# A change to a kernel

A Trainium2 kernel in raw Bass. Each change is traced through the code before it is run; then its result is given, and at the end why.

## The inputs

From the reference program:

~~~python
kernel_name = 'mk_gnn_preln_d2_gnn_r8_4f386d'
_drawn_inputs = setup_inputs
def setup_inputs(seed: int=0):
    np.random.seed(seed)
    _w = jnp.asarray
    def _rec_inputs():
        import jax
        import jax.numpy as jnp
        _gk = jax.random.key(seed)
        x = -0.0005121 + 1.001 * jax.random.normal(jax.random.fold_in(_gk, 1), (12500, 32), jnp.float32)
        src = jax.random.randint(jax.random.fold_in(_gk, 2), (400000,), 0, 12500, jnp.int32)
        dst = jax.random.randint(jax.random.fold_in(_gk, 3), (400000,), 0, 12500, jnp.int32)
        _o = jnp.argsort(dst, stable=True)
        src = src[_o]
        dst = dst[_o]
        edge_attr_32 = -9.77346e-05 + 0.999888 * jax.random.normal(jax.random.fold_in(_gk, 12), (400000, 32), jnp.float32)
        node_vec1 = jax.random.uniform(jax.random.fold_in(_gk, 13), (12500, 1), jnp.float32, 0.0, 0.999991)
        node_vec1_n2 = jax.random.uniform(jax.random.fold_in(_gk, 14), (12500, 1), jnp.float32, 0.0, 0.999991)
        return (x, src, dst, edge_attr_32, node_vec1, node_vec1_n2)
    x, src, dst, edge_attr_32, node_vec1, node_vec1_n2 = _rec_inputs()
    def _L0_gnn_setup():
        import jax, jax.numpy as jnp
        import numpy as np
        N_NODES = 12500
        N_EDGES = 200000
        D_FEAT = 32
        key = jax.random.key(seed)
        k1, k2, k3, k4, k5 = jax.random.split(key, 5)
        src_feats = jax.random.normal(k1, (N_NODES, D_FEAT), dtype=jnp.float32)
        cj = jax.random.uniform(k2, (N_NODES, 1), dtype=jnp.float32)
        ci = jax.random.uniform(k3, (N_NODES, 1), dtype=jnp.float32)
        src_idx = jax.random.randint(k4, (N_EDGES,), 0, N_NODES, dtype=jnp.int32)
        dst_idx = jax.random.randint(k5, (N_EDGES,), 0, N_NODES, dtype=jnp.int32)
        return {'src_feats': src_feats, 'cj': cj, 'ci': ci, 'src_idx': src_idx, 'dst_idx': dst_idx}
    _L0_gnn_all = _L0_gnn_setup()
    _L0_gnn_in = {k: v for k, v in _L0_gnn_all.items() if k in ()}
    del _L0_gnn_all
    def _L1_gnn_setup():
        import jax, jax.numpy as jnp
        import numpy as np
        N_NODES = 6250
        N_EDGES = 200000
        D_FEAT = 32
        key = jax.random.key(seed)
        k1, k2, k3, k4 = jax.random.split(key, 4)
        node_feat = jax.random.normal(k1, (N_NODES, D_FEAT), dtype=jnp.float32)
        edge_feat = jax.random.normal(k2, (N_EDGES, D_FEAT), dtype=jnp.float32)
        eps = jnp.zeros((1,), dtype=jnp.float32)
        src = jax.random.randint(k3, (N_EDGES,), 0, N_NODES, dtype=jnp.int64)
        dst = jax.random.randint(k4, (N_EDGES,), 0, N_NODES, dtype=jnp.int64)
        return {'node_feat': node_feat, 'edge_feat': edge_feat, 'eps': eps, 'src': src, 'dst': dst}
    _L1_gnn_all = _L1_gnn_setup()
    _L1_gnn_in = {k: v for k, v in _L1_gnn_all.items() if k in ('eps',)}
    del _L1_gnn_all
    return {'x': x, 'src': src, 'dst': dst, 'edge_attr_32': edge_attr_32, 'node_vec1': node_vec1, 'node_vec1_n2': node_vec1_n2, 'L1_gnn_eps': _L1_gnn_in['eps']}
def setup_inputs(seed=0):
    import zlib
    import numpy as np
    out = dict(_drawn_inputs(seed))
    spreads = {}
    factors = {}
    for name, (base, spread) in spreads.items():
        noise = np.random.default_rng([zlib.crc32(name.encode()), seed]).standard_normal(out[name].shape)
        drawn = base * np.exp(spread * noise) if base else spread * noise
        out[name] = jnp.asarray(drawn.astype(out[name].dtype))
    for name, factor in factors.items():
        out[name] = (out[name] * factor).astype(out[name].dtype)
    return out
~~~

## The kernel

This version passes the check below. Parts that the changes do not touch are left out, as marked.

~~~python
import concourse.bass as bass
from concourse import mybir
from contextlib import ExitStack
F32 = mybir.dt.float32
I32 = mybir.dt.int32
F16 = mybir.dt.float16
BF16 = mybir.dt.bfloat16
ALU = mybir.AluOpType
ACT = mybir.ActivationFunctionType
AX = mybir.AxisListType.X
LN_EPS = 1e-5
def gnn_two_layers(nc, x, src, dst, edge_attr, node_vec1, node_vec1_n2, eps, out):
    N, F = x.shape
    E = src.shape[0]
    P = 128
    J = 25
    UNITS = E // (P * J)
    SORTED = 3
    PLAIN = 2
    PER = SORTED + PLAIN
    BATCHES = UNITS // PER
# ... lines 22 to 25 left out
    NP = 125
    C = N // NP
    CHUNKS = 4
    CC = C // CHUNKS
    assert N == NP * C and C == CHUNKS * CC
    BUCKETS = C // 2
    TILES = 2 * BUCKETS
    CAP = 2 * P
    SLOTS = TILES * P
    GROUP = 10
    HALF = GROUP // 2
    GROUPS = TILES // GROUP
    assert TILES == GROUPS * GROUP and GROUPS % 2 == 0 and GROUP % 2 == 0
    S = 3
    WIDE = S * F
    WS = 128
    WA = 320
    WT = 224
    UP = WA - WT
    Q = P // F
    QN = (P // Q) * C
# ... lines 47 to 61 left out
    SIDE = 19
    HIGH, LOW = 0, 1
    DIRECTS = 2 * SIDE
    PJ = PLAIN * J
    MID = PJ - DIRECTS
    SUB = 5
    CUTS = (0, 5, 10, 15, 19)
    SIDE_STEPS = len(CUTS) - 1
    SUBS = 2 * SIDE_STEPS
# ... lines 71 to 102 left out
    x_v = x.rearrange("(p c) f -> p c f", c=C)
    out_v = out.rearrange("(p c) f -> p c f", c=C)
    cj_v = node_vec1.rearrange("(p c) o -> p (c o)", c=C)
    ci_v = node_vec1_n2.rearrange("(p c) o -> p (c o)", c=C)
    table0 = nc.dram_tensor("table0", (N, WIDE), BF16, kind="Internal").ap()
# ... lines 108 to 113 stand in the diff
    words = nc.dram_tensor("words", (BATCHES + SPARE, P * PJ), F32, kind="Internal").ap()
    ordered = nc.dram_tensor("ordered", (BATCHES + SPARE, P * PJ), F32, kind="Internal").ap()
# ... lines 116 to 119 left out
    records_b = records[0:BATCHES * SLOTS, :].rearrange("(b p t) w -> b p (t w)", p=P, t=TILES)
    ctx = ExitStack()
    with ctx:
        def sb(name, shape, dt=F32):
            return ctx.enter_context(nc.sbuf_tensor(name, shape, dt))
        def pb(name, shape, dt=F32):
            return ctx.enter_context(nc.psum_tensor(name, shape, dt))
        def sem(name):
            return ctx.enter_context(nc.semaphore(name))
        ident = sb("ident", [P, P])
        ident16 = sb("ident16", [P, P], F16)
        before = sb("before", [P, P], F16)
# ... lines 132 to 139 left out
        row_key = sb("row_key", [NP, 2])
# ... lines 141 to 154 left out
        centered_room = sb("centered", [P, C * F])
# ... lines 156 to 199 left out
        attr = room[:, PLAIN * J * F:2 * PLAIN * J * F].rearrange("p (k j f) -> p k j f", k=PLAIN, j=J)
# ... lines 201 to 203 left out
        record16 = record[:].rearrange("p h t w -> p (h t w)").bitcast(F16).rearrange("p (h t w) -> p h t w", h=2, t=TILES)
# ... lines 205 to 207 left out
        message = sb("message", [P, PLAIN, J, WIDE], BF16)
        GE = GROUP * P
        SIZES = [2 * 2 * GE, 2 * GROUP * WA, MESSAGES * GROUP * WIDE, 2 * GE]
        arena = sb("arena", [P, sum(SIZES)], BF16)
        starts = [sum(SIZES[0:k]) for k in range(len(SIZES))]
        src_onehot = arena[0:NP, 0:SIZES[0]].rearrange("p (k o e) -> p k o e", k=2, o=2)
# ... lines 214 to 218 left out
        key_row = arena[0:NP, starts[3]:starts[3] + SIZES[3]].bitcast(F16).rearrange("p (k e) -> p k e", k=2)
        PIECE = CC * F
        pieces = arena[:, 0:2 * 11 * PIECE].bitcast(F32).rearrange("p (k c f) -> p k c f", c=CC, f=F)
        assert sum(SIZES) >= 2 * 11 * PIECE
        nodes = [pieces[:, k, :, :] for k in range(CHUNKS)]
        product = [pieces[0:NP, k, :, :] for k in range(CHUNKS)]
        squares = [pieces[0:NP, CHUNKS + k, :, :] for k in range(CHUNKS)]
# ... lines 226 to 231 stand in the diff
        row_room = row_order[:].rearrange("p b e -> p (b e)")
        set_left = row_room[:, 0:WIDTH]
# ... lines 234 to 273 left out
        BANK = 512
        key_rows = [pb(f"key_rows{k}", [P, 2 * BANK], F16) for k in range(2)]
# ... lines 276 to 307 left out
        record_loaded = per_layer_half("record_loaded")
        plain_loaded = per_half("plain_loaded")
        gathered = per_layer_half("gathered")
        table_stored = per_layer("table_stored")
        scatters_begun = sem("scatters_begun")
        gathers_begun = sem("gathers_begun")
        loads_begun = sem("loads_begun")
        consts_ready = sem("consts_ready")
        ln_eps_ready = sem("ln_eps_ready")
        pool_steps = sem("pool_steps")
        ident_ready = sem("ident_ready")
# ... lines 319 to 344 left out
        parts_ready = sem("parts_ready")
        nodes_ready = sem("nodes_ready")
        result_ready = sem("result_ready")
# ... lines 348 to 353 stand in the diff
        dst_onehot_ready = per_layer("dst_onehot_ready")
        dst_paused = per_layer("dst_paused")
# ... lines 356 to 375 left out
        direct_copied_keys = sem("direct_copied_keys")
# ... lines 377 to 394 left out
        far_gathered = per_layer("far_gathered")
        far_steps = per_layer("far_steps")
        far_sum = sem("far_sum")
        far_first = sem("far_first")
        far_left = sem("far_left")
        far_second = sem("far_second")
        far_message = sem("far_message")
        far_key_ready = per_layer("far_key_ready")
        far_onehot = per_layer("far_onehot")
        far_agg = per_layer("far_agg")
# ... lines 405 to 426 left out
        def is_first(b):
            return isinstance(b, int) and b == 0
# ... lines 429 to 450 left out
        def after(b, h, u):
            return b + 1, 1 - h, u + h
        def at_least(eng, semaphore, value):
            if not isinstance(value, int) or value > 0:
                eng.wait_ge(semaphore, value)
# ... lines 456 to 482 left out
        def _(sp):
            def sp_at_least(semaphore, value):
                if not isinstance(value, int) or value > 0:
                    sp.wait_ge(semaphore, value)
                    sp.sem_inc(loads_begun, 1)
            def load_src_sorted(b, h):
                sp.dma_start(src_sorted[:, h, :].rearrange("p (v j) -> p v j", j=J),
                             src_b[bass.ds(b, 1), :, 0:SORTED, :].rearrange("o p v j -> (o p) v j")).then_inc(src_sorted_loaded[h], 16)
            def load_stage(b, h):
                for v in range(SORTED):
                    sp.dma_start(stage[:, h, v * J:(v + 1) * J, 0:F],
                                 attr_b[bass.ds(b, 1), :, v, :, :].rearrange("o p j f -> (o p) j f")).then_inc(stage_loaded[h], 16)
            def fill(b, h):
                sp.dma_start(records_b[bass.ds(b, 1), :, :].rearrange("o p (k n) -> (o p) k n", k=TILES // PAD),
                             pad[:].rearrange("p t w -> p (t w)").unsqueeze(1).to_broadcast([P, TILES // PAD, PAD * ROW])).then_inc(padded[h], 16)
            def load_record(l, b, h):
                sp.dma_start(record[:, h, :, :].rearrange("p t w -> p (t w)"),
                             records_b[bass.ds(b, 1), :, :].rearrange("o p n -> (o p) n")).then_inc(record_loaded[l][h], 16)
            load_src_sorted(0, 0)
            sp.dma_start(dst_first[:], dst.rearrange("(s n) -> s n", n=P * J)[:, 0:2]).then_inc(first_loaded, 16)
            sp.dma_start(dst_all[:, 0:PER, :], dst_pv[:, 0:PER, :]).then_inc(dst0_loaded, 16)
# ... lines 504 to 506 left out
            for k in range(CHUNKS):
                sp.dma_start(xs[:, chunk(k), :], x_v[:, chunk(k), :]).then_inc(x_loaded[k], 16)
            sp.dma_start(cj[:], cj_v).then_inc(small_loaded, 16)
            sp.dma_start(ci[:], ci_v).then_inc(small_loaded, 16)
            sp.dma_start(eps_in[:], eps.partition_broadcast(NP)).then_inc(small_loaded, 16)
            sp.dma_start(dst_all[:, PER:UNITS, :], dst_pv[:, PER:UNITS, :]).then_inc(dst_loaded, 16)
# ... lines 513 to 515 left out
            sp.dma_start(src_plain[:, 0, :].rearrange("p (v j) -> p v j", j=J),
                         src_b[BATCHES - 1, :, SORTED:PER, :]).then_inc(direct_loaded, 16)
# ... lines 518 to 520 left out
            def load_set(nth):
                sp.wait_ge(words_out, 16 * (nth + 2))
                sp.sem_inc(loads_begun, 1)
                sp.dma_start(set_left, words_rows[bass.ds(nth * P, P), :]).then_inc(set_loaded, 16)
            def step0(b, h, u, q, i):
                left = left_after(b)
                if left >= 2:
                    sp_at_least(scans_ready, b + 1)
                    load_src_sorted(b + 2, h)
# ... lines 530 to 541 stand in the diff
                    load_set(q + 2)
                if sorts_ahead(b) and i == 0:
                    sp.wait_ge(set_steps, SET_STEPS * (q + 2))
                    sp.sem_inc(loads_begun, 1)
                    sp.dma_start(ordered_rows[bass.ds((q + 1) * P, P), :], set_left).then_inc(words_out, 16)
                    sp.wait_ge(words_out, 16 * (q + 4))
                    sp.sem_inc(loads_begun, 1)
                    sp.dma_start(row_words, ordered_v[:, bass.ds((q + 1) * SET, SET), :]).then_inc(words_loaded, 16)
            over_fours(sp, step0)
            def load_far(l, s):
                sp.dma_start(src_plain[:, 0, 0:J], src_v[bass.ds(s, 1), :, :].rearrange("o p j -> (o p) j")).then_inc(far_loaded[l], 16)
                sp.dma_start(dst_far[:], dst_v[bass.ds(s, 1), :, :].rearrange("o p j -> (o p) j")).then_inc(far_loaded[l], 16)
                if l == 1:
                    sp.dma_start(attr[:, 0, :, :].rearrange("p j f -> p (j f)"),
                                 attr_v[bass.ds(s, 1), :, :].rearrange("o p n -> (o p) n")).then_inc(far_loaded[l], 16)
# ... lines 557 to 562 left out
            for k in range(PLAIN):
                sp_at_least(gathered[0][k], gathered_by(0, BATCHES - 1, k))
            far_loads(0)
            sp_at_least(wide_picked, DIRECTS * (BATCHES - 1))
            for k in range(CHUNKS):
                sp.dma_start(xs[:, chunk(k), :], x_v[:, chunk(k), :]).then_inc(x_loaded[k], 16)
            def load_plain(b, k):
# ... lines 570 to 576 stand in the diff
                load_plain(0, k)
            load_record(1, 1, 1)
            def step1(b, h, u):
                left = left_after(b)
                if left >= 1:
                    for k in range(PLAIN):
                        sp_at_least(plain_message, 2 * b + k + 1)
# ... lines 584 to 592 left out
            for k in range(CHUNKS):
                sp_at_least(result_ready, k + 1)
                sp.dma_start(out_v[NP // 2:NP, chunk(k), :], xs[NP // 2:NP, chunk(k), :]).then_inc(out_stored, 16)
            sp.wait_ge(out_stored, 32 * CHUNKS)
        @block.gpsimd
        def _(pool):
# ... lines 599 to 629 left out
                pool.memset(least_word[:, q:q + 1], float(groups.start * GROUP_WORDS)).then_inc(bounds_ready, 1)
                pool.memset(beyond_word[:, q:q + 1], float(groups.stop * GROUP_WORDS)).then_inc(bounds_ready, 1)
            pool.iota(members[:], pattern=[[1, MEMBERS]], base=0, channel_multiplier=0,
                      allow_small_or_imprecise_dtypes=True).then_inc(bounds_ready, 1)
            def gather_mid(h):
                pool.sem_inc(gathers_begun, 1)
                for j in range(MID):
                    pool.indirect_dma_start(
                        mid_message[:, j, :], None, table0,
                        bass.IndirectOffsetOnAxis(ap=mid_src[:, h, j:j + 1], axis=0)).then_inc(gathered[0][0], 16)
            def gather(l, k, tiles, landed, indices):
                pool.sem_inc(gathers_begun, 1)
                for j in tiles:
                    pool.indirect_dma_start(
                        message[:, k, j, :] if l == 0 else rows[:, k, j, :], None, table0 if l == 0 else table1,
                        bass.IndirectOffsetOnAxis(ap=indices[:, j:j + 1], axis=0)).then_inc(landed, 16)
            def scatter(b, h, u):
                at_least(pool, ranked, b)
                pool.wait_ge(stage_loaded[h], 16 * SORTED * u)
                pool.wait_ge(padded[h], 16 * u)
                pool.sem_inc(scatters_begun, 1)
# ... lines 651 to 656 left out
            def step0(b, h, u):
# ... lines 658 to 662 left out
                if is_last(b):
# ... lines 664 to 666 left out
                    pool.wait_ge(direct_done, DIRECTS * b)
# ... lines 668 to 675 left out
            with pool.If(any_beyond(pool) > 0):
                pool.wait_ge(plain_done[0], BATCHES + 1)
# ... lines 678 to 698 left out
        def _(act):
# ... lines 700 to 711 left out
            def table_part1(l, k):
                act.wait_ge(table_ready, l * CHUNKS + k + 1)
                nc.scalar.activation(parts[:, chunk(k), 0:F], centered[:, chunk(k), :], ACT.Copy).then_inc(part1_ready, 1)
            def store_table(l, k):
                if l == 0:
                    act.wait_ge(parts_ready, k + 1)
# ... lines 718 to 721 left out
            def clear_acc(l):
# ... lines 723 to 726 left out
                nc.scalar.activation(acc[:], zero[:, 0:1].to_broadcast([P, ACC]), ACT.Copy).then_inc(acc_zeroed, 1)
            for l in range(LAYERS):
# ... lines 729 to 741 left out
                def copy_keys(b, h, u, g):
                    nth = GROUPS * b + g
                    for k in range(2):
                        act.wait_ge(key_rows_ready[l], 2 * nth + k + 1)
                        if k == 0:
# ... lines 747 to 752 stand in the diff
                    for k in range(2):
                        act.wait_ge(candidates_ready[l], 2 * nth + k + 1)
                        nc.scalar.activation(
                            sorted_message[:, (2 * h + g) % MESSAGES, k * HALF:(k + 1) * HALF, :],
                            candidates[k][:, 0:HALF * WIDE].rearrange("p (t w) -> p t w", t=HALF), ACT.Copy).then_inc(message_ready[l], 1)
# ... lines 758 to 764 left out
                def second_part(b, h, u, g):
                    act.wait_ge(left_ready, GROUPS * b + g + 1)
                    nc.scalar.activation(sorted_message[:, (2 * h + g) % MESSAGES, :, F:2 * F], summed[:, (2 * h + g) % MESSAGES, :, :],
                                         ACT.Copy).then_inc(second_ready, 1)
                def copy_plain(b, k):
# ... lines 770 to 775 left out
                    nc.scalar.activation(plain_sums[:, k, :], plain_agg[k], ACT.Copy).then_inc(plain_copied[l], 1)
                def copy_pair(b):
                    act.wait_ge(direct_done, DIRECTS * (b + 1))
                    at_least(act, plain_joined_ready[0], b)
                    nc.scalar.activation(pair_sums, pair_agg, ACT.Copy).then_inc(plain_copied[0], 1)
                def copy_sorted(b, h):
                    act.wait_ge(sorted_done[l], GROUPS * (b + 1))
                    at_least(act, sorted_joined_ready[l], b)
                    nc.scalar.activation(sorted_sums[:], sorted_agg[h][0:WIDE, 0:WA], ACT.Copy).then_inc(sorted_copied[l], 1)
# ... lines 785 to 790 left out
                act.wait_ge(parts_ready, (l + 1) * CHUNKS)
                if l == 0:
                    act.wait_ge(direct_keyed, 1)
                    act.dma_start(words_v[:, 0:BATCHES, :], row_order[:]).then_inc(words_out, 16)
                    act.dma_start(words_v[:, BATCHES:BATCHES + SPARE, :], row_order[:, 0:SPARE, :]).then_inc(words_out, 16)
# ... lines 796 to 801 left out
                def copy_direct_keys(b, s):
                    act.wait_ge(direct_turned, SUBS * b + s + 1)
                    at_least(act, wide_ready, PAIRS * b + PAIRS_BY[max(s - 1, 0)])
                    n = len(STEPS[s][1]) * P
                    nc.scalar.activation(direct_row[:, s % 2, 0:n], key_rows[s % 2][0:NP, 0:n], ACT.Copy).then_inc(direct_copied_keys, 1)
# ... lines 807 to 813 left out
                def mid_onehots(b, q):
                    some = slice(q * MID // 4, (q + 1) * MID // 4)
                    act.wait_ge(mid_distances_ready, MID // 2 * b + -(-(q + 1) * MID // 8))
# ... lines 817 to 828 left out
                def copy_wide(b, h, n):
                    side, r = TILE_OF[n]
                    act.wait_ge(wide_picked, DIRECTS * b + n + 1)
                    at_least(act, direct_done, DIRECTS * b + n - 3)
                    for m in range(MEMBERS):
                        last = nc.scalar.activation(direct_message[n % DB][:, m * WIDE:(m + 1) * WIDE], candidates[n % 2][:, m * WIDE:(m + 1) * WIDE],
                                                    ACT.Copy, scale=member_is[:, h, side, r if side == HIGH else SIDE - 1 - r, m:m + 1])
# ... lines 836 to 847 stand in the diff
                            copy_direct_keys(b, g - 7)
                        if g + 2 < GROUPS:
# ... lines 850 to 854 left out
                    if not is_last(b):
                        act.wait_ge(rows_sorted, b + 1)
                        for n in range(DIRECTS):
                            s, i = STEP_OF[n]
                            if i == 0 and s + 2 < SUBS:
                                copy_direct_keys(b, s + 2)
                            copy_wide(b, h, n)
                            if n < MID // 2:
# ... lines 863 to 870 stand in the diff
                    else:
                        copy_candidates(*after(b, h, u), 0)
# ... lines 873 to 883 left out
                def window_onehots(b, k):
                    act.wait_ge(distances_ready, (GROUPS - 2) * BATCHES + 2 * b + k + 1)
                    nc.scalar.activation(plain_onehot[:, k, :, :], plain_onehot[:, k, :, :], ACT.Relu,
                                         bias=one[:, 0:1], scale=-1.0).then_inc(plain_onehot_ready[1], 1)
                def step1(b, h, u):
                    def plain_first_part(k):
                        act.wait_ge(plain_sum_ready, 2 * b + k + 1)
                        at_least(act, plain_done[1], 2 * b - 1 + k if not is_first(b) else 0)
                        nc.scalar.activation(message[:, k, :, 0:F], attr[:, k, :, :], ACT.Relu).then_inc(plain_first, 1)
                    def plain_second_part(k):
                        act.wait_ge(plain_left, 2 * b + k + 1)
                        nc.scalar.activation(message[:, k, :, F:2 * F], attr[:, k, :, :], ACT.Copy).then_inc(plain_second, 1)
# ... lines 896 to 925 left out
                over_batches(act, step0 if l == 0 else step1)
                if l == 1:
                    with act.If(any_beyond(act) > 0):
                        with act.Fori(0, UNITS) as s:
                            act.wait_ge(far_sum, s + 1)
                            nc.scalar.activation(message[:, 0, :, 0:F], attr[:, 0, :, :], ACT.Relu).then_inc(far_first, 1)
                            act.wait_ge(far_left, s + 1)
                            nc.scalar.activation(message[:, 0, :, F:2 * F], attr[:, 0, :, :], ACT.Copy).then_inc(far_second, 1)
            for k in range(CHUNKS):
                act.wait_ge(result_ready, k + 1)
                act.dma_start(out_v[0:NP // 2, chunk(k), :], xs[0:NP // 2, chunk(k), :]).then_inc(out_stored, 16)
            act.wait_ge(out_stored, 32 * CHUNKS)
        @block.tensor
        def _(pe):
# ... lines 940 to 955 left out
            for l in range(LAYERS):
                def turn_keys(b, h, u, g):
                    nth = GROUPS * b + g
                    if g == 0 and l == 0:
                        pe.wait_ge(record_loaded[0][0], 16 * (b + 1))
                        at_least(pe, direct_copied_keys, SUBS * b)
                    elif g == 0:
                        pe.wait_ge(record_loaded[1][h], 16 * u)
                    for k in range(2):
                        at_least(pe, key_rows_copied[l], 2 * nth - 1 + k if not (isinstance(nth, int) and nth == 0) else 0)
                        for t in range(HALF):
                            tile = g * GROUP + k * HALF + t
# ... lines 968 to 973 stand in the diff
                        pe.wait_ge(parts_ready, (l + 1) * CHUNKS)
                    pe.wait_ge(src_onehot_ready[l], 2 * nth + 2)
                    if l == 0:
                        if g == 0:
                            at_least(pe, wide_copied, DIRECTS * b)
                        for k in range(2):
                            at_least(pe, message_ready[l], 2 * nth - 1 + k if not (isinstance(nth, int) and nth == 0) else 0)
# ... lines 981 to 1032 left out
                def mid_products(b):
                    pe.wait_ge(plain_onehot_ready[0], 4 * b + 4)
                    pe.wait_ge(gathered[0][0], gathered_by(0, b, 0))
                    for j in range(MID):
                        last = nc.tensor.matmul(pair_agg, mid_message[:, j, :], mid_onehot[:, j, :], start=False, stop=False)
                    last.then_inc(plain_done[0], 1)
# ... lines 1039 to 1045 stand in the diff
                    for i, r in enumerate(ranks):
                        nth = r if side == HIGH else SIDE - 1 - r
                        column = direct_key[:, h, side, nth:nth + 1].to_broadcast([P, NP])
                        last = nc.tensor.transpose(key_rows[s % 2][0:NP, i * P:(i + 1) * P], column, ident16[:])
                    last.then_inc(direct_turned, 1)
                def pick_wide(b, n):
# ... lines 1052 to 1054 left out
                    else:
                        pe.wait_ge(wide_copied, DIRECTS * b + n - 1)
# ... lines 1057 to 1067 left out
                def direct_products(b, n):
                    pe.wait_ge(wide_copied, DIRECTS * b + n + 1)
                    pe.wait_ge(direct_onehot_ready, DIRECTS * b + n + 1)
# ... lines 1071 to 1083 left out
                def join_sorted(b):
                    pe.wait_ge(sorted_copied[l], b + 1)
                    if not is_first(b):
                        pe.wait_ge(acc_added[l], sorted_nth(l, b - 1) + 1)
                    nc.tensor.matmul(sorted_joined, join[:], sorted_sums[:], start=True, stop=True).then_inc(sorted_joined_ready[l], 1)
                def step0(b, h, u):
                    if is_last(b):
# ... lines 1091 to 1102 stand in the diff
                            products(b, h, u, g)
                        if g == 1 and not is_first(b):
# ... lines 1105 to 1112 left out
                    else:
                        for n in range(DIRECTS):
# ... lines 1115 to 1119 left out
                            if n == FIRST[SUBS - 2] and left_after(b) >= 2:
                                prefixes(b + 2)
                            pick_wide(b, n)
                            if 1 <= n <= DIRECTS - LATE:
# ... lines 1124 to 1131 stand in the diff
                    if is_last(b):
                        for k in range(PLAIN):
                            join_plain(b, k)
                def step1(b, h, u):
                    def group(g):
                        if ahead(l, b, h, u, g + 6):
                            turn_keys(*ahead(l, b, h, u, g + 6))
# ... lines 1139 to 1176 left out
        def _(dve):
# ... lines 1178 to 1406 left out
            def sort_set(u, some):
# ... lines 1408 to 1414 left out
                for r in some:
# ... lines 1416 to 1418 left out
                    if r < ROUNDS8 - 1:
                        dve.sem_inc(rounds_begun, 1)
# ... lines 1421 to 1434 left out
            def read_words(b, h, n):
# ... lines 1436 to 1465 left out
                for side in range(2):
                    step(nc.vector.tensor_tensor(member_is[:, h, side, :, :], ends(member)[:, side, :].unsqueeze(2).to_broadcast([P, SIDE, MEMBERS]),
                                                 members[:].unsqueeze(1).to_broadcast([P, SIDE, MEMBERS]), ALU.is_equal))
                dve.sem_inc(rows_sorted, 1)
                assert nth[0] == SORT_STEPS, nth
# ... lines 1471 to 1473 left out
            read_words(0, 0, 0)
# ... lines 1475 to 1486 stand in the diff
                    nth = GROUPS * b + g
                    if g == 0:
                        if l == 0:
                            dve.wait_ge(record_loaded[0][0], 16 * (b + 1))
                            if not is_first(b):
                                dve.wait_ge(wide_picked, DIRECTS * (b - 1) + FIRST[LAST_ARENA + 1])
                        else:
                            dve.wait_ge(record_loaded[1][h], 16 * u)
                        nc.vector.tensor_copy(dst_rel[:, h, :], record16[:, h * l, :, 2 * F + 1]).then_inc(dst_rel_ready[l], 1)
# ... lines 1496 to 1510 left out
                def after_first(b, h, u, g):
                    dve.wait_ge(first_ready, GROUPS * b + g + 1)
                    nc.vector.scalar_tensor_tensor(summed[:, (2 * h + g) % MESSAGES, :, :],
                                                   candidates[g % 2][:, 0:GROUP * F].rearrange("p (t f) -> p t f", f=F), 0.0,
                                                   sorted_message[:, (2 * h + g) % MESSAGES, :, 0:F], ALU.max, ALU.subtract).then_inc(left_ready, 1)
                def third_part(b, h, u, g):
                    dve.wait_ge(second_ready, GROUPS * b + g + 1)
                    m = sorted_message[:, (2 * h + g) % MESSAGES, :, :]
                    nc.vector.tensor_tensor(m[:, :, 2 * F:3 * F], summed[:, (2 * h + g) % MESSAGES, :, :], m[:, :, F:2 * F],
                                            ALU.subtract).then_inc(message_ready[1], 1)
# ... lines 1521 to 1536 left out
                def wide_onehots(b, s):
                    side, ranks, where = STEPS[s]
                    dve.wait_ge(direct_copied_keys, SUBS * b + s + 1)
                    held = [k for k in range(s) if ROOMS[k] == where]
                    if held:
                        dve.wait_ge(wide_picked, DIRECTS * b + FIRST[held[-1] + 1])
# ... lines 1543 to 1642 left out
                def step1(b, h, u):
# ... lines 1644 to 1647 left out
                    def plain_after_first(k):
                        dve.wait_ge(plain_first, 2 * b + k + 1)
                        nc.vector.scalar_tensor_tensor(attr[:, k, :, :], attr[:, k, :, :], 0.0, message[:, k, :, 0:F],
                                                       ALU.max, ALU.subtract).then_inc(plain_left, 1)
                    def plain_third(k):
                        dve.wait_ge(plain_second, 2 * b + k + 1)
                        nc.vector.tensor_tensor(message[:, k, :, 2 * F:3 * F], attr[:, k, :, :], message[:, k, :, F:2 * F],
                                                ALU.subtract).then_inc(plain_message, 1)
# ... lines 1656 to 1695 left out
                with dve.If(any_beyond(dve) > 0):
                    dve.sem_inc(far_added[l], 1)
                    with dve.Fori(0, UNITS) as s:
                        dve.wait_ge(far_loaded[l], (32 if l == 0 else 48) * (s + 1))
                        keys = key[:, bass.ds(s, 1), :].rearrange("p o j -> p (o j)")
                        nc.vector.tensor_scalar(far, keys, float(WS), None, ALU.is_ge).then_inc(far_steps[l], 1)
                        dve.wait_ge(far_steps[l], 2 * s + 1)
                        nc.vector.scalar_tensor_tensor(far_dst, dst_far[:], 1.0, far, ALU.add, ALU.mult).then_inc(far_steps[l], 1)
                        if l == 1:
                            dve.wait_ge(far_gathered[l], 16 * J * (s + 1))
                            nc.vector.tensor_tensor(attr[:, 0, :, :], attr[:, 0, :, :], rows[:, 0, :, :], ALU.add).then_inc(far_sum, 1)
                            dve.wait_ge(far_first, s + 1)
                            nc.vector.scalar_tensor_tensor(attr[:, 0, :, :], attr[:, 0, :, :], 0.0, message[:, 0, :, 0:F],
                                                           ALU.max, ALU.subtract).then_inc(far_left, 1)
                            dve.wait_ge(far_second, s + 1)
                            nc.vector.tensor_tensor(message[:, 0, :, 2 * F:3 * F], attr[:, 0, :, :], message[:, 0, :, F:2 * F],
                                                    ALU.subtract).then_inc(far_message, 1)
                        with dve.Fori(0, Q) as q:
                            with dve.Fori(0, KQ) as k:
                                done = s * FARS + q * KQ + k
                                dve.wait_ge(far_steps[l], 2 * s + 2)
                                nc.vector.tensor_scalar(far_key, far_dst, far_start[:, bass.ds(q * KQ + k, 1)], 1.0,
                                                        ALU.subtract, ALU.subtract).then_inc(far_key_ready[l], 1)
# ... lines 1719 to 1728 left out
                dve.sem_inc(acc_final, 1)
                dve.wait_ge(carry_ready, l + 1)
                link(nc.vector.tensor_tensor(acc[:, 0:WA], acc[:, 0:WA], sorted_joined, ALU.add))
                def read_nodes(k):
                    turned = acc[:, 0:QN].rearrange("p (r c) -> p c r", c=C)[:, chunk(k), :]
                    nc.vector.transpose(nodes[k], turned).then_inc(nodes_ready, 1)
# ... lines 1735 to 1774 left out
~~~

## The check

Each version is built for the chip and then run in the instruction-level simulator with its race detector on. The run must end, and the outputs must be finite and agree with the reference within bounds. A version can fail by a data race, a semaphore race, a deadlock, NaN or inf, wrong values, a read of memory that it has not written, or a refusal by the build. The simulator fills memory that was never written with NaN and refuses most reads of bytes that still belong to an earlier tile.

## Change 1, to the kernel above

~~~diff
--- before.py
+++ after.py
@@ -108,6 +108,9 @@
     table1 = nc.dram_tensor("table1", (N, F), F32, kind="Internal").ap()
     table0_v = table0.rearrange("(p c) f -> p c f", c=C)
     table1_v = table1.rearrange("(p c) f -> p c f", c=C)
+    turned = nc.dram_tensor("turned", (BATCHES, TILES * P), F16, kind="Internal").ap()
+    turned_t = turned.rearrange("b (t e) -> b t e", t=TILES)
+    turned_g = turned.rearrange("b (g e) -> (b g) e", g=GROUPS)
     records = nc.dram_tensor("records", (BATCHES * SLOTS + 2 * SE * P, ROW), F32, kind="Internal").ap()
     SET = 4
     SPARE = -BATCHES % SET
@@ -226,6 +229,12 @@
         left_over = [pieces[0:NP, 2 * CHUNKS + k, :, :] for k in range(3)]
         spread = arena[0:UNITS, 0:2 * P].bitcast(F32)
         plain_key = sb("plain_key", [P, PLAIN, J])
+        keys_turned = sb("keys_turned", [TILES, P], F16)
+        KEY_ROOMS = 4
+        more_rows = centered_room[0:NP, :].bitcast(F16)[:, 2 * C * F - 2 * GE:2 * C * F].rearrange("p (k e) -> p k e", k=2)
+        assert MID * WT <= 2 * C * F - 2 * GE
+        def key_of(l, g):
+            return more_rows[:, g % 2, :] if l == 0 and g % KEY_ROOMS >= 2 else key_row[:, g % 2, :]
         row_order = sb("row_order", [P, BATCHES, PJ])
         least_word = sb("least_word", [P, PJ], BF16)
         beyond_word = sb("beyond_word", [P, PJ], BF16)
@@ -348,6 +357,8 @@
         out_stored = sem("out_stored")
         key_rows_ready = per_layer("key_rows_ready")
         key_rows_copied = per_layer("key_rows_copied")
+        keys_stored = sem("keys_stored")
+        keys_loaded = sem("keys_loaded")
         src_onehot_ready = per_layer("src_onehot_ready")
         candidates_ready = per_layer("candidates_ready")
         dst_rel_ready = per_layer("dst_rel_ready")
@@ -530,12 +541,24 @@
                 sp_at_least(scattered[h], 16 * SE * u)
                 if is_first(b):
                     sp_at_least(direct_keyed, 1)
-                sp_at_least(key_rows_ready[0], 2 * GROUPS * b)
+                sp_at_least(key_rows_ready[0], b)
                 sp_at_least(dst_onehot_ready[0], GROUPS * b)
                 load_record(0, b, 0)
                 if left >= 2:
                     load_stage(b + 2, h)
                     fill(b + 2, h)
+                if is_first(b):
+                    sp_at_least(parts_ready, CHUNKS)
+                sp.wait_ge(key_rows_copied[0], b + 1)
+                sp.sem_inc(loads_begun, 1)
+                sp.dma_start(turned_t[bass.ds(b, 1), :, :].rearrange("o t e -> (o t) e"), keys_turned[:]).then_inc(keys_stored, 16)
+                sp.wait_ge(keys_stored, 16 * (b + 1))
+                for g in range(GROUPS):
+                    nth = GROUPS * b + g
+                    sp_at_least(src_onehot_ready[0], 2 * (nth - KEY_ROOMS + 1))
+                    if g == 0:
+                        sp.sem_inc(loads_begun, 1)
+                    sp.dma_start(key_of(0, g), turned_g[bass.ds(nth, 1), :].to_broadcast([NP, GE])).then_inc(keys_loaded, 16)
                 if is_first(b):
                     load_set(1)
                 if sorts_ahead(b) and i == 1:
@@ -570,7 +593,7 @@
                 sp.dma_start(src_plain[:, k, 0:J], src_v[bass.ds(unit_of(b, k), 1), :, :].rearrange("o p j -> (o p) j")).then_inc(plain_loaded[k], 16)
                 sp.dma_start(attr[:, k, :, :].rearrange("p j f -> p (j f)"),
                              attr_v[bass.ds(unit_of(b, k), 1), :, :].rearrange("o p n -> (o p) n")).then_inc(plain_loaded[k], 16)
-            sp_at_least(key_rows_ready[0], 2 * GROUPS * BATCHES)
+            sp_at_least(key_rows_ready[0], BATCHES)
             sp_at_least(dst_onehot_ready[0], GROUPS * BATCHES)
             load_record(1, 0, 0)
             for k in range(PLAIN):
@@ -747,6 +770,10 @@
                             at_least(act, src_onehot_ready[l], 2 * nth - 2)
                         nc.scalar.activation(key_row[:, g % 2, k * HALF * P:(k + 1) * HALF * P],
                                              key_rows[k][0:NP, 0:HALF * P], ACT.Copy).then_inc(key_rows_copied[l], 1)
+                def copy_turned(b):
+                    act.wait_ge(key_rows_ready[0], b + 1)
+                    at_least(act, keys_stored, 16 * b)
+                    nc.scalar.activation(keys_turned[:], key_rows[0][0:TILES, 0:P], ACT.Copy).then_inc(key_rows_copied[0], 1)
                 def copy_candidates(b, h, u, g):
                     nth = GROUPS * b + g
                     at_least(act, sorted_done[l], nth - 3)
@@ -836,12 +863,9 @@
                     last.then_inc(wide_copied, 1)
                 def step0(b, h, u):
                     if is_first(b):
-                        copy_keys(b, h, u, 0)
-                        copy_keys(b, h, u, 1)
+                        copy_turned(b)
                         copy_candidates(b, h, u, 0)
                     def group(g):
-                        if g + 3 < GROUPS:
-                            copy_keys(b, h, u, g + 3)
                         if g >= 1 and g + 1 < GROUPS:
                             tile_onehot(b, g + 1)
                         if g in (7, 8) and not is_last(b):
@@ -863,8 +887,8 @@
                                 mid_distances(b, h, range(2 * n, 2 * n + 2))
                             if n in (3, 5, 8, 10):
                                 mid_onehots(b, (3, 5, 8, 10).index(n))
-                            if n in (DIRECTS - 3, DIRECTS - 2):
-                                copy_keys(*after(b, h, u), n - (DIRECTS - 3))
+                            if n == DIRECTS - 3:
+                                copy_turned(b + 1)
                     if is_last(b):
                         for k in range(PLAIN):
                             copy_plain(b, k)
@@ -968,6 +992,10 @@
                             column = record16[:, h * l, tile, 2 * F:2 * F + 1].to_broadcast([P, NP])
                             last = nc.tensor.transpose(key_rows[k][0:NP, t * P:(t + 1) * P], column, ident16[:])
                         last.then_inc(key_rows_ready[l], 1)
+                def turn_all(b):
+                    pe.wait_ge(record_loaded[0][0], 16 * (b + 1))
+                    at_least(pe, direct_copied_keys, SUBS * b)
+                    nc.tensor.transpose(key_rows[0][0:TILES, 0:P], record16[:, 0, :, 2 * F], ident16[:]).then_inc(key_rows_ready[0], 1)
                 def pick(b, h, u, g):
                     nth = GROUPS * b + g
                     if isinstance(nth, int) and nth == 0:
@@ -1039,7 +1067,7 @@
                 def turn_direct_keys(b, h, s):
                     pe.wait_ge(rows_sorted, b + 1)
                     if s < 2:
-                        pe.wait_ge(key_rows_copied[0], 2 * GROUPS * (b + 1))
+                        pe.wait_ge(key_rows_copied[0], b + 1)
                     else:
                         pe.wait_ge(direct_copied_keys, SUBS * b + s - 1)
                     side, ranks, _ = STEPS[s]
@@ -1091,12 +1119,9 @@
                         pe.wait_ge(most_ready, 1)
                         nc.tensor.transpose(most_ps, most[:], ident[:]).then_inc(most_turned, 1)
                     if is_first(b):
-                        turn_keys(b, h, u, 0)
-                        turn_keys(b, h, u, 1)
+                        turn_all(b)
                         pick(b, h, u, 0)
                     def group(g):
-                        if g + 3 < GROUPS:
-                            turn_keys(b, h, u, g + 3)
                         if g in (7, 8) and not is_last(b):
                             turn_direct_keys(b, h, g - 7)
                         if g >= 0:
@@ -1124,8 +1149,8 @@
                                 direct_products(b, n - 1)
                             if n == FIRST[3]:
                                 mid_products(b)
-                            if n in (DIRECTS - 3, DIRECTS - 2):
-                                turn_keys(*after(b, h, u), n - (DIRECTS - 3))
+                            if n == DIRECTS - 3:
+                                turn_all(b + 1)
                         pick(*after(b, h, u), 0)
                         for n in range(DIRECTS - LATE, DIRECTS):
                             direct_products(b, n)
@@ -1475,12 +1500,15 @@
             for l in range(LAYERS):
                 def src_onehots(b, h, u, g):
                     nth = GROUPS * b + g
-                    dve.wait_ge(key_rows_copied[l], 2 * nth + 2)
+                    if l == 0:
+                        dve.wait_ge(keys_loaded, 16 * (nth + 1))
+                    else:
+                        dve.wait_ge(key_rows_copied[l], 2 * nth + 2)
                     if l == 0 and g == 0 and not is_first(b):
                         dve.wait_ge(wide_picked, DIRECTS * (b - 1) + FIRST[LAST_ARENA + 1])
                     at_least(dve, candidates_ready[l], 2 * nth - 2 if l == 0 else nth - 1)
                     for o in range(2):
-                        nc.vector.tensor_scalar(src_onehot[:, g % 2, o, :], key_row[:, g % 2, :], row_key[0:NP, o:o + 1],
+                        nc.vector.tensor_scalar(src_onehot[:, g % 2, o, :], key_of(l, g), row_key[0:NP, o:o + 1],
                                                 None, ALU.is_equal).then_inc(src_onehot_ready[l], 1)
                         dve.wait_ge(src_onehot_ready[l], 2 * nth + o + 1)
                 def dst_onehots(b, h, u, g):
~~~

### Trace

1. Inventory, in the diff's order.
- DRAM `turned` (BATCHES, TILES*P) F16, with views by tile and by group.
- SBUF `keys_turned` [TILES, P] F16; `more_rows` in the upper part of `centered_room`; `key_of` picks among four rooms for layer 0.
- New semaphores `keys_stored` and `keys_loaded`, one of each.
- SP `step0`: the wait before `load_record` becomes `b`. One store of `keys_turned` and ten broadcast loads per batch are added.
- SP before layer 1: the wait becomes `BATCHES`.
- ACT: `copy_turned` replaces the layer 0 `copy_keys` calls.
- PE: `turn_all` (one transpose into `key_rows[0]`) replaces the layer 0 `turn_keys` calls. `turn_direct_keys` waits for `b + 1`.
- DVE `src_onehots`: layer 0 waits on `keys_loaded` and reads `key_of(l, g)`.

2. Constants. N = 12500, so C = 100, BUCKETS = 50, TILES = 100, GROUP = 10, GROUPS = 10 and GE = 1280. E = 400000 gives UNITS = 125 and BATCHES = 25. DIRECTS = 38 and MID = 12. One row of `turned` holds 12800 elements, and each of the ten rows per batch in `turned_g` holds 1280 = GE. The views agree.

3. Is the transpose legal, and does its layout match? The input `record16[:, 0, :, 2 * F]` is [128, 100] F16, the output `key_rows[0][0:100, 0:128]` is F16, and the identity is F16. Each innermost run is 128 elements, even and unit step, so the two-at-a-time write of a 2-byte PE transpose lands correctly. Row t of `keys_turned` is tile t's keys, and ten rows in sequence make one group in the order that `t * P` gave before. This closes.

4. Does `more_rows` overlap live data? `centered_room` is 3200 fp32, or 6400 halves. The new rooms take halves 3840 to 6399. The assert compares `MID * WT` = 2688 with 3840 and holds. For the first batch the earlier content is `centered`, read by `table_part1`. The added `sp_at_least(parts_ready, CHUNKS)` stands before the store and the loads. What else lives in the upper part is left out; the printed assert covers the mid one-hots.

5. Producer chain for b = 0. `turn_all(0)` waits for `record_loaded[0][0] >= 16` and raises `key_rows_ready[0]` to 1. `copy_turned(0)` waits for 1 and raises `key_rows_copied[0]` to 1. SP waits for 1, stores, and waits for `keys_stored >= 16`. Only one store is in flight, so 16 means that it landed. The loads then read written DRAM. For b = 1, `at_least(act, keys_stored, 16)` protects `keys_turned` from being overwritten under the store. The last batch reaches 25 everywhere, matching `sp_at_least(key_rows_ready[0], BATCHES)`.

6. Are the rooms reused safely? g modulo 4 gives key_row 0, key_row 1, more 0, more 1. Within a batch, g = 4 writes key_row 0 after `src_onehot_ready[0] >= 2`, which means that group 0's two comparisons are done. g = 9 (room 1) waits for 12, so groups 0 to 5 are done, and group 5 was the last user of that room. Good.

7. Across batches 10 is not a multiple of 4. nth = 10 has g = 0 and takes key_row 0, last used by nth = 8. Its wait is `2 * (10 - 4 + 1)` = 14, which covers only nth = 0 to 6. Is key_row 0 overwritten while group 8 reads it? SP must first see `key_rows_copied[0] >= 2`. ACT gives this at `n == DIRECTS - 3` of step 0, after copying batch 0's candidates. Those copies wait on `candidates_ready`, and PE's pick waits for `src_onehot_ready[l] >= 2 * nth + 2`. The pick of nth = 9 therefore follows both comparisons of nth = 9, and nth = 8 precedes it. This suspicion closes through `copy_turned`.

8. Is `key_rows[0]` free for `turn_all(b + 1)`? It waits for `direct_copied_keys >= SUBS * (b + 1)`, so ACT has read the direct keys. In the other direction, `turn_direct_keys(b, h, 0)` waits for `key_rows_copied[0] >= b + 1`, the count after batch b's copy. Both directions hold.

9. Can the new waits cycle? SP in step b blocks until DVE has done group 6 of batch b, for the load of g = 9. DVE's group g needs load g, and load g needs only group g - 4. PE and ACT issue the next batch's turn at n = 35, and SP reaches the next `load_record` after the ten loads. No cycle appears in printed lines. `load_set(1)` now follows the ten loads; DVE's wait on `set_loaded` is left out, so nothing is concluded.

10. Do the `keys_loaded` counts identify the right load? The lines are:
`sp.dma_start(key_of(0, g), ...).then_inc(keys_loaded, 16)` for g = 0 to 9, and
`dve.wait_ge(keys_loaded, 16 * (nth + 1))`.
For b = 0 the waits before the loads are `2 * (nth - 3)`: -6, -4, -2, 0. `sp_at_least` skips all four. SP issues loads 0, 1, 2 and 3 one after another with no wait between them, so four DMAs are in flight on one semaphore. DVE for nth = 0 waits for 16.

11. Could queue order rescue step 10? The Trainium skill's DMA page says that completion is not FIFO per issuing engine: the increments are per SDMA engine, and two DMAs in flight on one semaphore can fill each other's count. With 125 partitions in the destination and a broadcast source, each load may use fewer than 16 rings, and the HWDGE sequencer then posts the remaining 16 - k increments at once. Four such loads could together give 16 or more before load 0's data lands. So `>= 16` can be met by increments of loads 1 to 3, while DVE reads `key_of(0, 0)` with load 0 still writing.

12. The same in a middle trip. For b = 1, nth = 10 waits on `src_onehot_ready` 14, nth = 11 on 16, nth = 12 on 18 and nth = 13 on 20. All of these are already met when the batch's loads begin, by step 7. Four loads are again in flight and DVE waits for 176 after load 10. For g >= 4, load g + 1 is issued once group g - 3 is compared, which does not require load g to have landed. The fault is present in every batch, 0 to 24.

13. Does another wait order these loads? SP never waits on `keys_loaded`, and no per-room semaphore exists. The sharing semaphores in the printed kernel are waited on as totals (`16 * SORTED * u`, `32 * CHUNKS`) or split by half (`record_loaded[l][h]`). The intermediate thresholds here have no such protection.

14. Weighing. Layout, room reuse, PSUM order and the store chain hold. The fault met first is `dve.wait_ge(keys_loaded, 16)` at nth = 0, a wait that increments of four unordered loads can meet. The resulting early read of `key_row` is its consequence, so the forecast is a semaphore race, with a data race on the same bytes as the second reading.

Verdict before the run: it fails with a semaphore race (chance of passing: 8 in 100).

### Result

The version failed with a semaphore race.

~~~text
SemaphoreRace: DVE (I-24122) waits for semaphore $173 keys_loaded >= 16, which can be met by SP (I-96) (incremented it to 16) and also by SP (I-99) (incremented it to 64): on hardware the wait may pass after either.
~~~

## Trying a fix

Step 10 found it: I-96 and I-99, the first four loads, bring `keys_loaded` to 16 and 64 unordered under DVE's wait for 16. Each load must follow its predecessor's full count. Step 9's open `load_set` order is likely a deadlock, so both calls return ahead of the loads.

~~~diff
--- before.py
+++ after.py
@@ -549,4 +549,8 @@
                     fill(b + 2, h)
                 if is_first(b):
+                    load_set(1)
+                if sorts_ahead(b) and i == 1:
+                    load_set(q + 2)
+                if is_first(b):
                     sp_at_least(parts_ready, CHUNKS)
                 sp.wait_ge(key_rows_copied[0], b + 1)
@@ -557,11 +561,8 @@
                     nth = GROUPS * b + g
                     sp_at_least(src_onehot_ready[0], 2 * (nth - KEY_ROOMS + 1))
+                    sp_at_least(keys_loaded, 16 * nth)
                     if g == 0:
                         sp.sem_inc(loads_begun, 1)
                     sp.dma_start(key_of(0, g), turned_g[bass.ds(nth, 1), :].to_broadcast([NP, GE])).then_inc(keys_loaded, 16)
-                if is_first(b):
-                    load_set(1)
-                if sorts_ahead(b) and i == 1:
-                    load_set(q + 2)
                 if sorts_ahead(b) and i == 0:
                     sp.wait_ge(set_steps, SET_STEPS * (q + 2))
~~~

Load `nth` starts only after `keys_loaded` reaches `16 * nth`, so every increment beyond DVE's `16 * (nth + 1)` is ordered after the increments that wait counts. No semaphore or memory is added, and the loads can still run up to four rooms ahead of the comparisons. SP waits only for its own earlier load, which adds no cycle. What remains is a hidden fault: other users of `more_rows`, or left-out sorting waits. A pass is more likely than not. Chance of passing: 69 in 100.

The patched version passed the check.

The pass confirms the ordering of the `keys_loaded` counts; the patched version was not run on a chip. The patch cures the fault with more order than needed: the loads no longer overlap one another. "Each load must follow its predecessor's full count" is too strong: one count per room would also do. I-96 and I-99 are not all four loads: by their counts they are the first and the fourth. The `load_set` move rests on a guess at left-out lines, and no run tested it alone or showed that deadlock.

## Why change 1 failed

With DMAs like these on one semaphore, an increment that a wait did not count is safe only if ordered after the wait or after the increments it counted. The Trainium skill's DMA page gives the ground: DMAs in flight together can fill each other's count. Before the change ACT wrote `key_row`, and that one engine's ordered copies raised `key_rows_copied`. A chip would be harmed too: DVE could compare a room whose load has not landed.

The trace in hindsight. The forecast of a semaphore race was right. Step 10 decided it, with the four skipped waits and the first threshold; step 11 supplied the rule.

Step 9 is false where it says "SP in step b blocks until DVE has done group 6 of batch b, for the load of g = 9". The wait in batch 0 is 2 * (9 - 4 + 1) = 12, which covers groups 0 to 5, as step 6 had it.

Step 7's closure leans on the pick and candidate copies of group 9, whose calls are partly left out. The patched version keeps that ordering and passed.

The result reports the shared count. The data race that step 14 named as the second reading was not reported, and the patched version passed without one.

To carry over. When one semaphore counts several DMAs and a consumer waits for intermediate totals, evaluate the producer's waits for the first trips and for a middle one, and count the DMAs in flight. With more than one, look for an increment beyond the awaited total that is ordered neither after the wait nor after the increments that the wait counts. One wait for the total of all loads in flight, a producer's wait for the previous load's full count, or a semaphore per room whose next load is issued after the wait on the earlier one each leaves no such increment.
